# A change to a kernel

A Trainium2 kernel in Tile for eight cores. Each change is traced through the code before it is run; then its result is given, and at the end why.

## The inputs

From the reference program:

~~~python
kernel_name = 'mk_prb_d1_jaxref_r8_455eb1'
~~~

The reference program's inputs, by name, type and shape, before any split over the cores:

~~~text
L0_attn_hidden_states: bfloat16 [1, 1024, 512]
L0_attn_in_proj_w: bfloat16 [18560, 512]
L0_attn_conv_w: bfloat16 [10240, 1, 4]
L0_attn_conv_b: bfloat16 [10240]
L0_attn_dt_bias: bfloat16 [128]
L0_attn_A_log: bfloat16 [128]
L0_attn_D: bfloat16 [128]
L0_attn_norm_w: bfloat16 [8192]
L0_attn_out_proj_w: bfloat16 [512, 8192]
L0_ffn_c1_w: bfloat16 [16, 512]
L0_ffn_c2_w: bfloat16 [1792, 16]
L0_ffn_w1: bfloat16 [1792, 512]
L0_ffn_w2t: bfloat16 [1792, 512]
~~~

## The kernel

This version passes the check below. Lines that stand in the diff are not repeated here, as marked.

~~~python
import concourse.bass as bass
import concourse.tile as tile
from concourse import mybir
from concourse.kernels.custom_comms.mesh import (
    tile_mesh_allgather_device,
    tile_mesh_reducescatter_device,
)
ALL8 = ("core_a", "core_b", "hbm")
BF = mybir.dt.bfloat16
F32 = mybir.dt.float32
ACT = mybir.ActivationFunctionType
ALU = mybir.AluOpType
AX = mybir.AxisListType
P = 128
HID = 512
T = 1024
NC_ = T // P
KK = HID // P
H = 16
HD = 64
# ... lines 21 to 27 stand in the diff
        "L0_attn_A_log": (ALL8,),
        "L0_attn_D": (ALL8,),
        "L0_attn_norm_w": (ALL8,),
        "L0_attn_out_proj_w": (None, ALL8),
        "L0_ffn_c2_w": (ALL8, None),
        "L0_ffn_w1": (ALL8, None),
        "L0_ffn_w2t": (ALL8, None),
    }
def kernel(tc, ins, outs):
    nc = tc.nc
    x_d = ins["L0_attn_hidden_states"]
    w_d = ins["L0_attn_in_proj_w"]
    cw_d = ins["L0_attn_conv_w"]
    cb_d = ins["L0_attn_conv_b"]
    out = outs[0]
    pid = nc.sync.partition_id()
    with (
        tc.sbuf_pool(name="const", bufs=1) as cst,
        tc.sbuf_pool(name="raw", bufs=1) as rawp,
        tc.sbuf_pool(name="work", bufs=2) as wk,
        tc.psum_pool(name="ps", bufs=2) as ps,
    ):
        def psA(shape, name, dt=F32):
            return ps.tile(shape, dt, name=name, tag="A", bufs=3)
        def psY(shape, name):
            return ps.tile(shape, F32, name=name, tag="Y", bufs=3)
        def psT(shape, name, dt=BF):
            return ps.tile(shape, dt, name=name, tag="T", bufs=2)
        def r8(shape, name):
# ... lines 57 to 103 stand in the diff
        nc.sync.dma_start(out=wo[:], in_=ins["L0_attn_out_proj_w"].rearrange("(mb p) c -> p mb c", p=P))
        nw = cst.tile([P, 8], BF, name="nw")
        for dl in range(8):
            nc.sync.dma_start(
# ... lines 108 to 130 stand in the diff
            else:
                eng.tensor_copy(out=out, in_=in_)
        def transpose_group(srcs, dst, width=P, eng=None, rows=P):
            n = len(srcs)
            pt = psT([P, n, width], "ptr")
            for i, s in enumerate(srcs):
# ... lines 137 to 165 stand in the diff
        nc.scalar.activation(out=za[:], in_=za[:], func=ACT.Ln, bias=1.0)
        dt = cst.tile([P, NC_, H], F32, name="dt")
        nc.vector.scalar_tensor_tensor(out=dt[:], in0=z[:], scalar=0.0, in1=za[:], op0=ALU.max, op1=ALU.add)
        Ab = cst.tile([P, H], F32, name="Ab")
        nc.scalar.activation(out=Ab[:], in_=alog[:], func=ACT.Exp)
        a = cst.tile([P, NC_, H], F32, name="a")
        nc.vector.scalar_tensor_tensor(out=a[:], in0=dt[:], scalar=-1.0,
                                       in1=Ab[:].unsqueeze(1).broadcast_to([P, NC_, H]),
                                       op0=ALU.mult, op1=ALU.mult)
        abf = cst.tile([P, NC_, H], BF, name="abf")
        nc.vector.tensor_copy(out=abf[:], in_=a[:])
        cums = psA([P, 3, NC_ * H], "cums")
        af = a[:].rearrange("p c h -> p (c h)")
        nc.tensor.matmul(cums[:, 0, :], le_f[:], af, start=True, stop=True)
        nc.tensor.matmul(cums[:, 1, :], gt_f[:], af, start=True, stop=True)
# ... lines 181 to 186 stand in the diff
        nc.vector.tensor_copy(out=e_b[:], in_=edec[:, 0])
        wdec = cst.tile([P, NC_, H], BF, name="wdec")
# ... lines 189 to 284 stand in the diff
                nc.scalar.copy(out=wop[:, mb].rearrange("p q dl h -> p h dl q"),
                               in_=wo[:, mb, :].rearrange("p (h dl q) -> p h dl q", h=16, dl=8, q=8))
            for q in range(8):
                pt = psT([P, 4, P], "ptr")
                for mb in range(4):
                    nc.tensor.transpose(pt[:, mb, :], wop[:, mb, q].rearrange("p dl h -> p (dl h)"), ident[:])
                nc.vector.tensor_scalar(out=woT[:, q, :], in0=pt[:].rearrange("p a b -> p (a b)"),
                                        scalar1=nwf[:, q:q + 1], scalar2=None, op0=ALU.mult)
        def bch(t_, n=HD):
            return t_.unsqueeze(1).broadcast_to([P, n, H])
        def stage1(c):
# ... lines 296 to 309 stand in the diff
            if c < NC_ - 1:
                nc.gpsimd.tensor_tensor(out=xw, in0=xtf, in1=bch(wdec[:, c, :]), op=ALU.mult)
            nc.gpsimd.tensor_tensor(out=Dx, in0=xtf, in1=bch(dD[:]), op=ALU.mult)
            gm = psT([P, P], "gm", F32)
            nc.tensor.matmul(gm[:], BCT[:, 0, tsl], BCT[:, 1, tsl], start=True, stop=True)
            Gm = wk.tile([P, P], BF, name="Gm")
            nc.vector.tensor_tensor(out=Gm[:], in0=gm[:], in1=le_b[:], op=ALU.mult)
            nc.vector.tensor_tensor(out=L[:, c], in0=L[:, c],
                                    in1=Gm[:].unsqueeze(1).broadcast_to([P, H, P]), op=ALU.mult)
            for hf in range(2):
                gp = psA([P, 4, H, 8], "gp")
                for k in range(KK):
                    nc.tensor.matmul(gp[:].rearrange("p q h d -> p (q h d)"), xnT[:, k, tsl],
                                     wgT[:, k, hf * 4:(hf + 1) * 4, :].rearrange("p q c -> p (q c)"),
                                     start=(k == 0), stop=(k == KK - 1))
                nc.scalar.activation(out=sg[:, hf * 4:(hf + 1) * 4].rearrange("p q d h -> p q h d"),
                                     in_=gp[:], func=ACT.Silu)
            fp = psA([P, 2, INT], "fp")
# ... lines 328 to 354 stand in the diff
            u = D["Dx"]
            if c > 0:
                t1 = wk.tile([P, HD, H], BF, name="t1")
                for hf in range(2):
                    cs = psY([P, 32, H], "cs")
                    nc.tensor.matmul(cs[:].rearrange("p d h -> p (d h)"), BCT[:, 1, tsl],
                                     Sprev[:, hf * 32:(hf + 1) * 32, :].rearrange("p d h -> p (d h)"),
                                     start=True, stop=True)
                    nc.vector.tensor_tensor(out=t1[:, hf * 32:(hf + 1) * 32, :], in0=cs[:],
                                            in1=bch(e_b[:, c, :], 32), op=ALU.mult)
# ... lines 365 to 382 stand in the diff
                Yd = psY([P, 8, HD], "Yd")
                for h in range(8):
# ... lines 385 to 392 stand in the diff
            yf = D["y"][:].rearrange("p d h -> p (d h)")
# ... lines 394 to 435 stand in the diff
~~~

## The check

Each version is built for the chip and then run in the instruction-level simulator with its race detector on. The run must end, and the outputs must be finite and agree with the reference within bounds. A version can fail by a data race, a semaphore race, a deadlock, NaN or inf, wrong values, a read of memory that it has not written, or a refusal by the build. The simulator fills memory that was never written with NaN and refuses most reads of bytes that still belong to an earlier tile. Tile gives a tile its slot at its first write; tiles of one tag take their slots in the order in which the code first writes them, while other ready work may be reordered; a deadlock over slots is found when the kernel is built.

## Change 1, to the kernel above

~~~diff
--- before.py
+++ after.py
@@ -21,7 +21,7 @@
 DIN = 8192
 GRP = 1024
 INT = 224
-RPIECE = 2
+PIECES = (2, 2, 2, 1, 1)
 def input_shard_spec():
     return {
         "L0_attn_dt_bias": (ALL8,),
@@ -57,47 +57,69 @@
             return rawp.tile(shape, BF, name=name, tag="r8", bufs=5)
         xin = []
         for g in range(4):
-            t_ = r8([P, 2, HID], "xin") if False else wk.tile([P, 2, HID], BF, name="xin", bufs=4)
+            t_ = wk.tile([P, 2, HID], BF, name="xin", bufs=4)
             nc.sync.dma_start(out=t_[:], in_=x_d[0, g * 2 * P:(g + 1) * 2 * P, :].rearrange("(c p) k -> p c k", p=P))
             xin.append(t_)
         pida = nc.scalar.partition_id()
         wdc = rawp.tile([32, HID], BF, name="wdc")
         nc.scalar.dma_start(out=wdc[0:16, :], in_=w_d[bass.ds(pida * H + (2 * DIN + 2048), H), :])
         nc.scalar.dma_start(out=wdc[16:32, :], in_=ins["L0_ffn_c1_w"][:, :])
+        wb = rawp.tile([P, 2, HID], BF, name="wb")
+        for i in range(2):
+            nc.scalar.dma_start(out=wb[:, i, :], in_=w_d[bass.ds(pida * P + (2 * DIN + 1024 * i), P), :])
+        wx = r8([P, 8, HID], "wx")
+        wxsrc = w_d[bass.ds(pid * GRP + DIN, GRP), :].rearrange("(p q) k -> p q k", q=8)
+        for i in range(2):
+            nc.sync.dma_start(out=wx[:, i * 4:(i + 1) * 4], in_=wxsrc[:, i * 4:(i + 1) * 4])
+        cwx = cst.tile([P, 8, 4], BF, name="cwx")
+        cwb = cst.tile([P, 2, 4], BF, name="cwb")
+        cbb = cst.tile([P, 2], BF, name="cbb")
+        cbx = cst.tile([P, 8], BF, name="cbx")
+        onesf = cst.tile([P, P], F32, name="onesf")
+        nc.gpsimd.memset(onesf[:], 1.0)
+        onesb = cst.tile([P, P], BF, name="onesb")
+        nc.vector.memset(onesb[:], 1.0)
+        def tri(name, cmp, base, pat, mult, src, dt_):
+            f = cst.tile([P, P], dt_, name=name)
+            nc.gpsimd.affine_select(out=f[:], in_=src[:], compare_op=cmp, fill=0.0,
+                                    base=base, pattern=[[pat, P]], channel_multiplier=mult)
+            return f
+        ident = tri("identb", ALU.is_equal, 0, -1, 1, onesb, BF)
         alog = cst.tile([P, H], BF, name="alog")
         dtb = cst.tile([P, H], BF, name="dtb")
         dD = cst.tile([P, H], BF, name="dD")
         for t_, nm in ((dtb, "L0_attn_dt_bias"), (alog, "L0_attn_A_log"), (dD, "L0_attn_D")):
             nc.gpsimd.dma_start(out=t_[:], in_=ins[nm][:].unsqueeze(0).broadcast_to([P, H]))
-        wx = r8([P, 8, HID], "wx")
-        nc.scalar.dma_start(
-            out=wx[:],
-            in_=w_d[bass.ds(pida * GRP + DIN, GRP), :].rearrange("(p q) k -> p q k", q=8),
-        )
-        wb = rawp.tile([P, 2, HID], BF, name="wb")
-        nc.sync.dma_start(out=wb[:, 0, :], in_=w_d[bass.ds(pid * P + 2 * DIN, P), :])
-        nc.sync.dma_start(out=wb[:, 1, :], in_=w_d[bass.ds(pid * P + (2 * DIN + 1024), P), :])
-        cwx = cst.tile([P, 8, 4], BF, name="cwx")
-        nc.sync.dma_start(
-            out=cwx[:],
-            in_=cw_d[bass.ds(pid * GRP, GRP), 0, :].rearrange("(p q) k -> p q k", q=8),
-        )
-        cwb = cst.tile([P, 2, 4], BF, name="cwb")
-        cbb = cst.tile([P, 2], BF, name="cbb")
-        for i in range(2):
-            nc.sync.dma_start(out=cwb[:, i, :], in_=cw_d[bass.ds(pid * P + (DIN + 1024 * i), P), 0, :])
-            nc.sync.dma_start(out=cbb[:, i:i + 1], in_=cb_d[bass.ds(pid * P + (DIN + 1024 * i), P)].unsqueeze(1))
-        cbx = cst.tile([P, 8], BF, name="cbx")
-        nc.sync.dma_start(out=cbx[:], in_=cb_d[bass.ds(pid * GRP, GRP)].rearrange("(p q) -> p q", q=8))
+        le_f = tri("lef", ALU.is_ge, 0, 1, -1, onesf, F32)
+        le_b = tri("leb", ALU.is_ge, 0, 1, -1, onesb, BF)
+        gt_f = tri("gtf", ALU.is_gt, 0, -1, 1, onesf, F32)
+        gt_b = tri("gtb", ALU.is_gt, 0, -1, 1, onesb, BF)
+        mhalf = cst.tile([P, 2], F32, name="mhalf")
+        nc.gpsimd.memset(mhalf[:, 0:1], -0.5)
+        nc.gpsimd.memset(mhalf[:, 1:2], 0.5)
+        eps = cst.tile([P, 1], F32, name="eps")
+        nc.vector.memset(eps[:], 1e-5)
+        nc.scalar.preload_act_table_set("natural_log_exp_and_others")
+        leE = cst.tile([P, P, H], BF, name="leE")
+        nc.scalar.copy(out=leE[:], in_=le_b[:].unsqueeze(2).broadcast_to([P, P, H]))
         wg = r8([P, 8, HID], "wg")
         nc.sync.dma_start(
             out=wg[:],
             in_=w_d[bass.ds(pid * GRP, GRP), :].rearrange("(p q) k -> p q k", q=8),
         )
+        nc.sync.dma_start(
+            out=cwx[:],
+            in_=cw_d[bass.ds(pid * GRP, GRP), 0, :].rearrange("(p q) k -> p q k", q=8),
+        )
+        nc.sync.dma_start(out=cbx[:], in_=cb_d[bass.ds(pid * GRP, GRP)].rearrange("(p q) -> p q", q=8))
+        for i in range(2):
+            nc.sync.dma_start(out=cwb[:, i, :], in_=cw_d[bass.ds(pid * P + (DIN + 1024 * i), P), 0, :])
+            nc.sync.dma_start(out=cbb[:, i:i + 1], in_=cb_d[bass.ds(pid * P + (DIN + 1024 * i), P)].unsqueeze(1))
         w1 = rawp.tile([112, 2, HID], BF, name="w1")
         nc.sync.dma_start(out=w1[:], in_=ins["L0_ffn_w1"].rearrange("(q p) k -> p q k", q=2))
-        c2 = rawp.tile([112, 2, 16], BF, name="c2")
-        nc.sync.dma_start(out=c2[:], in_=ins["L0_ffn_c2_w"].rearrange("(q p) k -> p q k", q=2))
+        c2 = rawp.tile([112, 2, 2, 16], BF, name="c2")
+        for i in range(2):
+            nc.sync.dma_start(out=c2[:, :, i, :], in_=ins["L0_ffn_c2_w"].rearrange("(q p) k -> p q k", q=2))
         w2 = cst.tile([112, 2, HID], BF, name="w2")
         nc.sync.dma_start(out=w2[:], in_=ins["L0_ffn_w2t"].rearrange("(q p) k -> p q k", q=2))
         wo = r8([P, 4, GRP], "wo")
@@ -108,23 +130,6 @@
                 out=nw[dl * 16:(dl + 1) * 16, :],
                 in_=ins["L0_attn_norm_w"].rearrange("(h dl q) -> dl h q", h=16, dl=8)[dl],
             )
-        onesf = cst.tile([P, P], F32, name="onesf")
-        nc.gpsimd.memset(onesf[:], 1.0)
-        def tri(name, cmp, base, pat, mult):
-            f = cst.tile([P, P], F32, name=name + "f")
-            b = cst.tile([P, P], BF, name=name + "b")
-            nc.gpsimd.affine_select(out=f[:], in_=onesf[:], compare_op=cmp, fill=0.0,
-                                    base=base, pattern=[[pat, P]], channel_multiplier=mult)
-            nc.vector.tensor_copy(out=b[:], in_=f[:])
-            return f, b
-        _, ident = tri("idn", ALU.is_equal, 0, -1, 1)
-        le_f, le_b = tri("le", ALU.is_ge, 0, 1, -1)
-        gt_f, gt_b = tri("gt", ALU.is_gt, 0, -1, 1)
-        mhalf = cst.tile([P, 8], F32, name="mhalf")
-        nc.gpsimd.memset(mhalf[:], -0.5)
-        leE = cst.tile([P, P, H], BF, name="leE")
-        nc.vector.tensor_copy(out=leE[:], in_=le_b[:].unsqueeze(2).broadcast_to([P, P, H]))
-        nc.scalar.preload_act_table_set("natural_log_exp_and_others")
         def cp(eng, out, in_):
             if eng is nc.scalar:
                 nc.scalar.copy(out=out, in_=in_)
@@ -137,29 +142,67 @@
                 nc.tensor.transpose(pt[0:rows, i, :], s, ident[0:s.shape[0], 0:s.shape[0]])
             cp(eng or nc.vector, dst, pt[0:rows])
         xnT = cst.tile([P, KK, T], BF, name="xnT")
-        for c in range(NC_):
-            st = wk.tile([P, 6], F32, name="st")
-            mv = wk.tile([P, 2], F32, name="mv")
-            rs = wk.tile([P, 1], F32, name="rs")
-            xn = wk.tile([P, HID], BF, name="xn")
-            xv = xin[c // 2][:, c % 2, :]
-            nc.vector.bn_stats(out=st[:], in_=xv)
-            nc.vector.bn_aggr(out=mv[:], in_=st[:])
-            nc.gpsimd.tensor_scalar(out=rs[:], in0=mv[:, 1:2], scalar1=1e-5, scalar2=None, op0=ALU.add)
-            nc.gpsimd.tensor_tensor(out=rs[:], in0=rs[:], in1=mhalf[:, 0:1], op=ALU.pow)
-            nc.vector.tensor_scalar(out=xn[:], in0=xv, scalar1=mv[:, 0:1], scalar2=rs[:],
-                                    op0=ALU.subtract, op1=ALU.mult)
-            transpose_group([xn[:, k * P:(k + 1) * P] for k in range(KK)],
-                            xnT[:, :, c * P:(c + 1) * P], eng=nc.scalar)
+        def layernorm(g):
+            mv = wk.tile([P, 4, 2], F32, name="mv")
+            rs = wk.tile([P, 4], F32, name="rs")
+            for j in range(4):
+                c = g * 4 + j
+                st = wk.tile([P, 6], F32, name="st")
+                nc.vector.bn_stats(out=st[:], in_=xin[c // 2][:, c % 2, :])
+                nc.vector.bn_aggr(out=mv[:, j, :], in_=st[:])
+            nc.scalar.activation(out=rs[:], in_=mv[:, :, 1], func=ACT.Ln, bias=eps[:])
+            nc.scalar.activation(out=rs[:], in_=rs[:], func=ACT.Exp, scale=-0.5)
+            for j in range(4):
+                c = g * 4 + j
+                xn = wk.tile([P, HID], BF, name="xn")
+                nc.vector.tensor_scalar(out=xn[:], in0=xin[c // 2][:, c % 2, :], scalar1=mv[:, j, 0:1],
+                                        scalar2=rs[:, j:j + 1], op0=ALU.subtract, op1=ALU.mult)
+                transpose_group([xn[:, k * P:(k + 1) * P] for k in range(KK)],
+                                xnT[:, :, c * P:(c + 1) * P], eng=nc.scalar)
         wdcT = cst.tile([P, KK, 32], BF, name="wdcT")
-        transpose_group([wdc[:, k * P:(k + 1) * P] for k in range(KK)], wdcT[:], width=32)
-        zp = psA([P, NC_, H], "zp")
+        wbT = cst.tile([P, KK, 2, P], BF, name="wbT")
+        wxT = r8([P, KK, 8, P], "wxT")
+        layernorm(0)
+        for i in range(2):
+            transpose_group([wb[:, i, k * P:(k + 1) * P] for k in range(KK)], wbT[:, :, i, :], eng=nc.scalar)
+        transpose_group([wdc[:, k * P:(k + 1) * P] for k in range(KK)], wdcT[:], width=32, eng=nc.scalar)
+        layernorm(1)
+        for q in range(8):
+            transpose_group([wx[:, q, k * P:(k + 1) * P] for k in range(KK)], wxT[:, :, q, :],
+                            eng=(nc.vector if q % 2 else nc.scalar))
+        PAD = 3
+        bpre = cst.tile([P, 2, PAD + T], BF, name="bpre")
+        nc.vector.memset(bpre[:, :, 0:PAD], 0.0)
+        xpre = cst.tile([P, 8, 2, PAD + 512], BF, name="xpre")
+        nc.vector.memset(xpre[:, :, 0, 0:PAD], 0.0)
+        cwxf = cst.tile([P, 8, 4], F32, name="cwxf")
+        cwbf = cst.tile([P, 2, 4], F32, name="cwbf")
+        dgb = cst.tile([P, 2, 4, P], BF, name="dgb")
+        BCT = cst.tile([P, 2, T], BF, name="BCT")
+        Btok = cst.tile([P, NC_, P], BF, name="Btok")
+        def proj1(dst, lhs, th):
+            pp = psA([P, 512], "pp")
+            for k in range(KK):
+                nc.tensor.matmul(pp[:], lhs(k), xnT[:, k, th * 512:(th + 1) * 512],
+                                 start=(k == 0), stop=(k == KK - 1))
+            nc.scalar.copy(out=dst, in_=pp[:])
+        def proj(th):
+            t0 = th * 512
+            for i in range(2):
+                proj1(bpre[:, i, PAD + t0:PAD + t0 + 512], lambda k: wbT[:, k, i, :], th)
+            for q in range(8):
+                proj1(xpre[:, q, th, PAD:], lambda k: wxT[:, k, q, :], th)
+                if th == 0:
+                    nc.gpsimd.tensor_copy(out=xpre[:, q, 1, 0:PAD], in_=xpre[:, q, 0, 512:])
+        proj(0)
+        zp = psA([P, NC_, 32], "zp")
         for c in range(NC_):
             for k in range(KK):
-                nc.tensor.matmul(zp[:, c, :], xnT[:, k, c * P:(c + 1) * P], wdcT[:, k, 0:16],
+                nc.tensor.matmul(zp[:, c, :], xnT[:, k, c * P:(c + 1) * P], wdcT[:, k, :],
                                  start=(k == 0), stop=(k == KK - 1))
         z = cst.tile([P, NC_, H], F32, name="z")
-        nc.vector.tensor_tensor(out=z[:], in0=zp[:], in1=dtb[:].unsqueeze(1).broadcast_to([P, NC_, H]), op=ALU.add)
+        nc.vector.tensor_tensor(out=z[:], in0=zp[:, :, 0:16], in1=dtb[:].unsqueeze(1).broadcast_to([P, NC_, H]),
+                                op=ALU.add)
         za = cst.tile([P, NC_, H], F32, name="za")
         nc.vector.scalar_tensor_tensor(out=za[:], in0=z[:], scalar=-1.0, in1=z[:], op0=ALU.mult, op1=ALU.min)
         nc.scalar.activation(out=za[:], in_=za[:], func=ACT.Exp)
@@ -181,6 +224,22 @@
         nc.tensor.matmul(cums[:, 2, :], onesf[:], af, start=True, stop=True)
         edec = cst.tile([P, 3, NC_, H], F32, name="edec")
         nc.scalar.activation(out=edec[:].rearrange("p s c h -> p s (c h)"), in_=cums[:], func=ACT.Exp)
+        L = cst.tile([P, NC_, H, P], BF, name="L")
+        Rs = {}
+        def makeR(c, eng):
+            R = wk.tile([P, P, H], BF, name="R", tag="r4", bufs=4)
+            eng.tensor_tensor(out=R[:], in0=leE[:], in1=abf[:, c, :].unsqueeze(1).broadcast_to([P, P, H]),
+                              op=ALU.mult)
+            Rs[c] = R
+        for c in range(NC_):
+            makeR(c, nc.gpsimd if c in (2, 5, 7) else nc.vector)
+            R = Rs[c]
+            for b in range(4):
+                df = psY([P, 32, H], "df")
+                nc.tensor.matmul(df[:].rearrange("p i h -> p (i h)"), gt_b[:],
+                                 R[:, b * 32:(b + 1) * 32, :].rearrange("p i h -> p (i h)"), start=True, stop=True)
+                nc.scalar.activation(out=L[:, c, :, b * 32:(b + 1) * 32].rearrange("p h i -> p i h"),
+                                     in_=df[:], func=ACT.Exp)
         dtbf = cst.tile([P, NC_, H], BF, name="dtbf")
         nc.vector.tensor_copy(out=dtbf[:], in_=dt[:])
         e_b = cst.tile([P, NC_, H], BF, name="e_b")
@@ -189,96 +248,50 @@
         nc.vector.tensor_tensor(out=wdec[:], in0=edec[:, 1], in1=dt[:], op=ALU.mult)
         sdec = cst.tile([P, NC_, H], BF, name="sdec")
         nc.vector.tensor_copy(out=sdec[:], in_=edec[:, 2])
-        wxT = r8([P, KK, 8, P], "wxT")
-        for q in range(8):
-            transpose_group([wx[:, q, k * P:(k + 1) * P] for k in range(KK)], wxT[:, :, q, :])
-        wbT = cst.tile([P, KK, 2, P], BF, name="wbT")
-        for i in range(2):
-            transpose_group([wb[:, i, k * P:(k + 1) * P] for k in range(KK)], wbT[:, :, i, :])
-        L = cst.tile([P, NC_, H, P], BF, name="L")
-        for c in range(NC_):
-            R = wk.tile([P, P, H], BF, name="R", tag="r4", bufs=3)
-            nc.vector.tensor_tensor(out=R[:], in0=leE[:], in1=abf[:, c, :].unsqueeze(1).broadcast_to([P, P, H]),
-                                    op=ALU.mult)
-            for b in range(4):
-                df = psY([P, 32, H], "df")
-                nc.tensor.matmul(df[:].rearrange("p i h -> p (i h)"), gt_b[:],
-                                 R[:, b * 32:(b + 1) * 32, :].rearrange("p i h -> p (i h)"), start=True, stop=True)
-                nc.scalar.activation(out=L[:, c, :, b * 32:(b + 1) * 32].rearrange("p h i -> p i h"),
-                                     in_=df[:], func=ACT.Exp)
-        PAD = 3
-        bpre = cst.tile([P, 2, PAD + T], BF, name="bpre")
-        nc.vector.memset(bpre[:, :, 0:PAD], 0.0)
-        xpre = cst.tile([P, 8, 2, PAD + 512], BF, name="xpre")
-        nc.vector.memset(xpre[:, :, 0, 0:PAD], 0.0)
-        cwxf = cst.tile([P, 8, 4], F32, name="cwxf")
+        uhl = cst.tile([P, NC_, 2, 16], BF, name="uhl")
+        nc.vector.tensor_copy(out=uhl[:, :, 0, :], in_=zp[:, :, 16:32])
+        nc.vector.tensor_tensor(out=uhl[:, :, 1, :], in0=zp[:, :, 16:32], in1=uhl[:, :, 0, :], op=ALU.subtract)
         nc.vector.tensor_copy(out=cwxf[:], in_=cwx[:])
-        cwbf = cst.tile([P, 2, 4], F32, name="cwbf")
         nc.vector.tensor_copy(out=cwbf[:], in_=cwb[:])
-        cbbf = cst.tile([P, 2], F32, name="cbbf")
-        nc.vector.tensor_copy(out=cbbf[:], in_=cbb[:])
-        cbxf = cst.tile([P, 8], F32, name="cbxf")
-        nc.vector.tensor_copy(out=cbxf[:], in_=cbx[:])
-        dgb = cst.tile([P, 2, 4, P], BF, name="dgb")
         for i in range(2):
             for k in range(4):
                 nc.vector.tensor_scalar(out=dgb[:, i, k, :], in0=ident[:], scalar1=cwbf[:, i, k:k + 1],
                                         scalar2=None, op0=ALU.mult)
-        BCT = cst.tile([P, 2, T], BF, name="BCT")
-        Btok = cst.tile([P, NC_, P], BF, name="Btok")
-        def proj(dst, lhs, th):
-            pp = psA([P, 512], "pp")
-            for k in range(KK):
-                nc.tensor.matmul(pp[:], lhs(k), xnT[:, k, th * 512:(th + 1) * 512],
-                                 start=(k == 0), stop=(k == KK - 1))
-            nc.scalar.copy(out=dst, in_=pp[:])
-        def half(th):
+        def conv(th):
             t0 = th * 512
-            for i in range(2):
-                proj(bpre[:, i, PAD + t0:PAD + t0 + 512], lambda k: wbT[:, k, i, :], th)
-            for q in range(8):
-                proj(xpre[:, q, th, PAD:], lambda k: wxT[:, k, q, :], th)
-                if th == 0:
-                    nc.gpsimd.tensor_copy(out=xpre[:, q, 1, 0:PAD], in_=xpre[:, q, 0, 512:])
             for i in range(2):
                 pp = psA([P, 512], "pp")
                 for k in range(4):
                     nc.tensor.matmul(pp[:], dgb[:, i, k, :], bpre[:, i, t0 + k:t0 + k + 512],
                                      start=(k == 0), stop=(k == 3))
-                nc.scalar.activation(out=BCT[:, i, t0:t0 + 512], in_=pp[:], func=ACT.Silu, bias=cbbf[:, i:i + 1])
+                nc.scalar.activation(out=BCT[:, i, t0:t0 + 512], in_=pp[:], func=ACT.Silu, bias=cbb[:, i:i + 1])
             transpose_group([BCT[:, 0, t0 + c * P:t0 + (c + 1) * P] for c in range(4)],
                             Btok[:, th * 4:(th + 1) * 4, :], eng=nc.scalar)
             for q in range(8):
-                tp = wk.tile([P, 4, 512], BF, name="tp", tag="r4", bufs=3)
+                tp = wk.tile([P, 4, 512], BF, name="tp", tag="r4", bufs=4)
                 for k in range(4):
                     nc.vector.tensor_scalar(out=tp[:, k, :], in0=xpre[:, q, th, k:k + 512],
                                             scalar1=cwxf[:, q, k:k + 1], scalar2=None, op0=ALU.mult)
                 nc.vector.tensor_tensor(out=tp[:, 0:2, :], in0=tp[:, 0:2, :], in1=tp[:, 2:4, :], op=ALU.add)
-                nc.vector.tensor_tensor(out=tp[:, 0, :], in0=tp[:, 0, :], in1=tp[:, 1, :], op=ALU.add)
+                nc.gpsimd.tensor_tensor(out=tp[:, 0, :], in0=tp[:, 0, :], in1=tp[:, 1, :], op=ALU.add)
                 nc.scalar.activation(out=xpre[:, q, th, PAD:], in_=tp[:, 0, :], func=ACT.Silu,
-                                     bias=cbxf[:, q:q + 1])
-        uT = cst.tile([16, 2, T], BF, name="uT")
+                                     bias=cbx[:, q:q + 1])
+        uT = cst.tile([32, NC_, P], BF, name="uT")
         w1T = cst.tile([P, KK, 2, 112], BF, name="w1T")
-        c2T = cst.tile([16, 2, 112], BF, name="c2T")
+        c2T = cst.tile([32, 2, 112], BF, name="c2T")
         wgT = cst.tile([P, KK, 8, P], BF, name="wgT")
         woT = cst.tile([P, 8, HID], BF, name="woT")
         nwf = cst.tile([P, 8], F32, name="nwf")
         wop = r8([P, 4, 8, 8, 16], "wop")
         def gate_weights():
             for q in range(8):
-                transpose_group([wg[:, q, k * P:(k + 1) * P] for k in range(KK)], wgT[:, :, q, :], eng=nc.scalar)
+                transpose_group([wg[:, q, k * P:(k + 1) * P] for k in range(KK)], wgT[:, :, q, :], eng=nc.vector)
         def ffn_weights():
             for q in range(2):
                 transpose_group([w1[:, q, k * P:(k + 1) * P] for k in range(KK)], w1T[:, :, q, :], width=112)
-            transpose_group([c2[:, q, :] for q in range(2)], c2T[:], width=112, rows=16)
-            for th in range(2):
-                up = psA([16, 512], "up")
-                for k in range(KK):
-                    nc.tensor.matmul(up[:], wdcT[:, k, 16:32], xnT[:, k, th * 512:(th + 1) * 512],
-                                     start=(k == 0), stop=(k == KK - 1))
-                sl = slice(th * 512, (th + 1) * 512)
-                nc.scalar.copy(out=uT[:, 0, sl], in_=up[:])
-                nc.vector.tensor_tensor(out=uT[:, 1, sl], in0=up[:], in1=uT[:, 0, sl], op=ALU.subtract)
+            transpose_group([c2[:, q].rearrange("p i k -> p (i k)") for q in range(2)], c2T[:], width=112, rows=32)
+            transpose_group([uhl[:, c].rearrange("p i k -> p (i k)") for c in range(NC_)], uT[:], rows=32,
+                            eng=nc.scalar)
         def out_weights():
             nc.vector.tensor_copy(out=nwf[:], in_=nw[:])
             for mb in range(4):
@@ -296,14 +309,14 @@
             D = {}
             tsl = slice(c * P, (c + 1) * P)
             ck = r8([P, 4, GRP], "ck")
-            D["ck"] = ck
             sg = ck[:, 0].rearrange("p (q d h) -> p q d h", q=8, d=8)
             xt = ck[:, 1].rearrange("p (q d h) -> p q d h", q=8, d=8)
             Dx, xs, xw = (ck[:, i].rearrange("p (d h) -> p d h", d=HD) for i in (1, 2, 3))
             D.update(sg=sg, Dx=Dx, xs=xs, xw=xw)
             pt = psT([P, 8, H, 8], "ptx")
             for q in range(8):
-                nc.tensor.transpose(pt[:, q].rearrange("p h d -> p (h d)"), xpre[:, q, c // 4, PAD + (c % 4) * P:PAD + (c % 4 + 1) * P], ident[:])
+                nc.tensor.transpose(pt[:, q].rearrange("p h d -> p (h d)"),
+                                    xpre[:, q, c // 4, PAD + (c % 4) * P:PAD + (c % 4 + 1) * P], ident[:])
             nc.scalar.copy(out=xt.rearrange("p q d h -> p q h d"), in_=pt[:])
             xtf = xt.rearrange("p q d h -> p (q d) h")
             nc.vector.tensor_tensor(out=xs, in0=xtf, in1=bch(dtbf[:, c, :]), op=ALU.mult)
@@ -328,27 +341,20 @@
             for k in range(KK):
                 nc.tensor.matmul(fp[:, 0, :], xnT[:, k, tsl], w1T[:, k].rearrange("p q c -> p (q c)"),
                                  start=(k == 0), stop=(k == KK - 1))
-            for i in range(2):
-                nc.tensor.matmul(fp[:, 1, :], uT[:, i, tsl], c2T[:].rearrange("p q c -> p (q c)"),
-                                 start=(i == 0), stop=(i == 1))
+            nc.tensor.matmul(fp[:, 1, :], uT[:, c, :], c2T[:].rearrange("p q c -> p (q c)"),
+                             start=True, stop=True)
             mx = wk.tile([P, 7], F32, name="mx")
             iv = fp[:, 1, :].rearrange("p (b s) -> p b s", s=32)
             nc.vector.tensor_reduce(out=mx[:], in_=iv, axis=AX.X, op=ALU.max)
             mk = wk.tile([P, 7, 32], BF, name="mk")
             nc.vector.tensor_tensor(out=mk[:], in0=iv, in1=mx[:].unsqueeze(2).broadcast_to([P, 7, 32]), op=ALU.is_ge)
-            hm = wk.tile([P, INT], BF, name="hm")
+            hm = wk.tile([P, INT], BF, name="hm", bufs=3)
             nc.vector.scalar_tensor_tensor(out=hm[:], in0=fp[:, 0, :], scalar=0.0,
                                            in1=mk[:].rearrange("p b s -> p (b s)"), op0=ALU.max, op1=ALU.mult)
-            hT = wk.tile([112, 2, P], BF, name="hT")
-            transpose_group([hm[:, q * 112:(q + 1) * 112] for q in range(2)], hT[:], rows=112, eng=nc.scalar)
-            p2 = psA([P, HID], "p2")
-            for q in range(2):
-                nc.tensor.matmul(p2[:], hT[:, q, :], w2[:, q, :], start=(q == 0), stop=(q == 1))
-            p2s = wk.tile([P, HID], BF, name="p2s")
-            nc.scalar.copy(out=p2s[:], in_=p2[:])
-            D["p2s"] = p2s
+            D["hm"] = hm
             return D
-        state = {"S": None}
+        state = {"S": None, "piece": 0}
+        piece_of = [(p, j, n) for p, n in enumerate(PIECES) for j in range(n)]
         def stage2(c, D):
             tsl = slice(c * P, (c + 1) * P)
             Sprev = state["S"]
@@ -365,18 +371,18 @@
                 u = t1[:]
                 nc.vector.tensor_tensor(out=u, in0=u, in1=D["Dx"], op=ALU.add)
             if c < NC_ - 1:
-                Sd = Snew = wk.tile([P, HD, H], BF, name="Sst")
+                Snew = wk.tile([P, HD, H], BF, name="Sst")
                 if c > 0:
+                    Sd = wk.tile([P, HD, H], BF, name="Sd", bufs=1)
                     nc.gpsimd.tensor_tensor(out=Sd[:], in0=Sprev[:], in1=bch(sdec[:, c, :]), op=ALU.mult)
                 for hf in range(2):
                     dS = psY([P, 32, H], "dS")
                     hs = slice(hf * 32, (hf + 1) * 32)
                     nc.tensor.matmul(dS[:].rearrange("p d h -> p (d h)"), Btok[:, c, :],
                                      D["xw"][:, hs, :].rearrange("p d h -> p (d h)"), start=True, stop=True)
-                    if c > 0:
-                        nc.vector.tensor_tensor(out=Snew[:, hs, :], in0=dS[:], in1=Sd[:, hs, :], op=ALU.add)
-                    else:
-                        nc.vector.tensor_copy(out=Snew[:, hs, :], in_=dS[:])
+                    nc.scalar.copy(out=Snew[:, hs, :], in_=dS[:])
+                if c > 0:
+                    nc.vector.tensor_tensor(out=Snew[:], in0=Snew[:], in1=Sd[:], op=ALU.add)
                 state["S"] = Snew
             y = wk.tile([P, HD, H], BF, name="y")
             for hf in range(2):
@@ -385,8 +391,8 @@
                     nc.tensor.matmul(Yd[:, h, :], L[:, c, hf * 8 + h, :], D["xs"][:, :, hf * 8 + h],
                                      start=True, stop=True)
                 hs = slice(hf * 8, (hf + 1) * 8)
-                nc.vector.tensor_tensor(out=y[:, :, hs], in0=Yd[:].rearrange("p h d -> p d h"), in1=u[:, :, hs],
-                                        op=ALU.add)
+                nc.scalar.copy(out=y[:, :, hs].rearrange("p d h -> p h d"), in_=Yd[:])
+            nc.vector.tensor_tensor(out=y[:], in0=y[:], in1=u, op=ALU.add)
             nc.vector.tensor_tensor(out=y[:], in0=y[:], in1=D["sg"].rearrange("p q d h -> p (q d) h"), op=ALU.mult)
             D["y"] = y
         def stage3(c, D):
@@ -394,42 +400,60 @@
             sq = wk.tile([P, GRP], BF, name="sq", bufs=1)
             ssq = wk.tile([P, 1], F32, name="ssq")
             nc.scalar.activation(out=sq[:], in_=yf, func=ACT.Square, accum_out=ssq[:])
-            rr = wk.tile([P, 1], F32, name="rr")
-            nc.gpsimd.tensor_scalar(out=rr[:], in0=ssq[:], scalar1=1.0 / GRP, scalar2=1e-5, op0=ALU.mult, op1=ALU.add)
-            nc.gpsimd.tensor_tensor(out=rr[:], in0=rr[:], in1=mhalf[:, 0:1], op=ALU.pow)
+            ms = wk.tile([P, 1], F32, name="ms")
+            rr = wk.tile([P, 2], F32, name="rr")
+            nc.gpsimd.tensor_scalar(out=ms[:], in0=ssq[:], scalar1=1.0 / GRP, scalar2=1e-5, op0=ALU.mult, op1=ALU.add)
+            nc.gpsimd.tensor_tensor(out=rr[:], in0=ms[:].broadcast_to([P, 2]), in1=mhalf[:], op=ALU.pow)
             yT = wk.tile([P, 8, P], BF, name="yT")
             transpose_group([yf[:, q * P:(q + 1) * P] for q in range(8)], yT[:], eng=nc.scalar)
+            hs = wk.tile([P, INT], BF, name="hs")
+            nc.vector.tensor_scalar(out=hs[:], in0=D["hm"][:], scalar1=rr[:, 1:2], scalar2=None, op0=ALU.mult)
+            hT = wk.tile([112, 2, P], BF, name="hT")
+            transpose_group([hs[:, q * 112:(q + 1) * 112] for q in range(2)], hT[:], rows=112, eng=nc.scalar)
             p1 = psA([P, HID], "p1")
             for q in range(8):
-                nc.tensor.matmul(p1[:], yT[:, q, :], woT[:, q, :], start=(q == 0), stop=(q == 7))
-            j = c % RPIECE
+                nc.tensor.matmul(p1[:], yT[:, q, :], woT[:, q, :], start=(q == 0), stop=False)
+            for q in range(2):
+                nc.tensor.matmul(p1[:], hT[:, q, :], w2[:, q, :], start=False, stop=(q == 1))
+            pc, j, n = piece_of[c]
             if j == 0:
-                state["part"] = wk.tile([P, RPIECE, HID], BF, name="part")
+                state["part"] = wk.tile([P, n, HID], BF, name="part", bufs=3)
             part = state["part"]
-            nc.vector.scalar_tensor_tensor(out=part[:, j, :], in0=p1[:], scalar=rr[:], in1=D["p2s"][:],
-                                           op0=ALU.mult, op1=ALU.add)
-            if j == RPIECE - 1:
-                c0 = c - j
-                xr = wk.tile([P, RPIECE, HID], BF, name="xin", bufs=4)
-                nc.sync.dma_start(out=xr[:], in_=x_d[0, c0 * P:(c0 + RPIECE) * P, :].rearrange("(c p) k -> p c k", p=P))
-                mine = wk.tile([P, RPIECE, HID // 8], BF, name="mine")
-                tile_mesh_reducescatter_device(
-                    tc, mine[:], part[:], "R p c (S f) -> S p c f", replica_groups=[list(range(8))])
-                every = wk.tile([P, RPIECE, 8, HID // 8], BF, name="every")
-                tile_mesh_allgather_device(
-                    tc, every[:], mine[:], "R p c f -> S p c R f", replica_groups=[list(range(8))])
-                fin = every[:].rearrange("p c r f -> p c (r f)")
-                nc.vector.tensor_tensor(out=fin, in0=fin, in1=xr[:], op=ALU.add)
-                nc.sync.dma_start(
-                    out=out[0, c0 * P:(c0 + RPIECE) * P, :].rearrange("(c p) m -> p c m", p=P), in_=fin)
-        half(0)
+            nc.scalar.activation(out=part[:, j, :], in_=p1[:], func=ACT.Copy, scale=rr[:, 0:1])
+            return (c - j, n, part) if j == n - 1 else None
+        def reduce_piece(c0, n, part):
+            xr = wk.tile([P, n, HID], BF, name="xin", bufs=4)
+            nc.sync.dma_start(out=xr[:], in_=x_d[0, c0 * P:(c0 + n) * P, :].rearrange("(c p) k -> p c k", p=P))
+            mine = wk.tile([P, n, HID // 8], BF, name="mine")
+            tile_mesh_reducescatter_device(
+                tc, mine[:], part[:], "R p c (S f) -> S p c f", replica_groups=[list(range(8))])
+            return c0, n, mine, xr
+        def gather_piece(c0, n, mine, xr):
+            every = wk.tile([P, n, 8, HID // 8], BF, name="every")
+            tile_mesh_allgather_device(
+                tc, every[:], mine[:], "R p c f -> S p c R f", replica_groups=[list(range(8))])
+            fin = every[:].rearrange("p c r f -> p c (r f)")
+            nc.vector.tensor_tensor(out=fin, in0=fin, in1=xr[:], op=ALU.add)
+            nc.sync.dma_start(
+                out=out[0, c0 * P:(c0 + n) * P, :].rearrange("(c p) m -> p c m", p=P), in_=fin)
+        proj(1)
+        conv(0)
         ffn_weights()
         gate_weights()
-        half(1)
+        conv(1)
         out_weights()
-        Ds = {0: stage1(0)}
-        for c in range(NC_):
-            if c + 1 < NC_:
-                Ds[c + 1] = stage1(c + 1)
-            stage2(c, Ds[c])
-            stage3(c, Ds.pop(c))
+        with tc.manual_schedule(engines={mybir.EngineType.Pool}):
+            Ds = {0: stage1(0), 1: stage1(1)}
+            red = gat = None
+            for c in range(NC_):
+                stage2(c, Ds[c])
+                if red:
+                    gat = reduce_piece(*red)
+                    red = None
+                if c + 2 < NC_:
+                    Ds[c + 2] = stage1(c + 2)
+                if gat:
+                    gather_piece(*gat)
+                    gat = None
+                red = stage3(c, Ds.pop(c))
+            gather_piece(*reduce_piece(*red))
~~~

### Trace

1. Hunks in order.
 - `RPIECE` becomes `PIECES = (2, 2, 2, 1, 1)`.
 - Loads are reordered. `onesb`, `eps` and a two-column `mhalf` appear. `tri` makes one tile per call. `c2` becomes [112,2,2,16].
 - The layernorm handles four chunks at a time through Ln and Exp. The `wb`, `wdc` and `wx` transposes and `proj(0)` move up.
 - `zp` becomes [P,8,32]. The `R` loop moves and tag `r4` goes from 3 to 4 bufs. `uhl` is new.
 - `cbbf` and `cbxf` go. `uT` becomes [32,8,P] and `c2T` [32,2,112].
 - `hm` takes bufs=3 and `p2s` goes. `Sd` is a separate tile with bufs=1.
 - `ms`, `hs` and a wider `rr` are new. `part` takes bufs=3.
 - `reduce_piece` and `gather_piece` are split, under `manual_schedule` for Pool.

2. Pieces. `piece_of` is (0,0,2),(0,1,2),(1,0,2),(1,1,2),(2,0,2),(2,1,2),(3,0,1),(4,0,1). At c=1 `stage3` returns (0,2,part), and c=2 reduces and gathers it. At c=6 it returns (6,1,part), consumed at c=7. At c=7 it returns (7,1,part), consumed after the loop. Rows 0..7 are each stored once.

3. Can tag `r8` with 5 slots deadlock? First writes run `wx`, `wg`, `wo`, `wxT`, `wop`, then `ck`0. `wx` is finally read by its transposes, before `ck`0. `wg` is finished in `gate_weights`. `wo` is finished in `out_weights`. `wxT` is finished in `proj(1)`, and `wop` in `out_weights`. At c=0 the live ones are 0, 1 and 2; at c=5 they are 5, 6 and 7. Every release comes earlier in the code.

4. Other rings. `hm` at c=0 holds chunks 0, 1 and 2 in 3 slots; chunk 3 is written at c=1, after `stage3(0)` read chunk 0. `Sst` at c takes the slot of c-2, last read in `stage2(c-1)`. `Sd` with one slot is read by the vector add of the same stage before the next gpsimd write. `part` gets three slots for at most two live pieces. No cycle appears.

5. PSUM. Tags A, Y and T take 3+3+2 = 8 banks. `zp` is 8·32·4 = 1024 bytes, `cums` 1536 bytes, and the `uT` transpose target 8·128·2 = 2048 bytes. Each fits one bank. `zp` stays live until `uhl`, with only `cums` written in tag A in between, so `pp` in `proj(1)` still finds slots. In `zp` each chunk's four matmuls finish before the next `start`, so a cleared bit costs nothing.

6. Values. `uhl` holds bf16(u) and u minus that. `uT` stacks them as 32 rows, and `c2T` repeats c2 in both halves, so one K=32 matmul gives the old sum. `rr` is ms^-0.5 and ms^0.5. `hs` = hm·ms^0.5 goes into `p1`, and the final scale multiplies by ms^-0.5, leaving hm·w2 intact. `rs` = exp(-0.5·ln(var+eps)) matches the old power.

7. First writers. `eps` is memset before the layernorm. `bpre[:, :, 0:PAD]` and `xpre[:, :, 0, 0:PAD]` are memset, and the second half's pad is copied in `proj(0)` before `conv(0)` overwrites `xpre`. That is the pre-activation value the convolution needs. `dgb` is filled before `conv`. `c2[:, :, i, :]` is loaded for both i.

8. Operand legality. All new PSUM readers are vector or scalar; no gpsimd instruction reads PSUM. `bias=cbb[:, i:i + 1]` is bf16 on ScalarE. The Trainium skill's ScalarE page allows per-partition pointer operands but does not give their dtype, so this stays open.

9. Space. New tiles are many: `r4` +4096, `part` +2048, `Sd` +2048, `hm` +448, `hs` +896, with `p2s` -2048 and `uT` -2048. The total is formed in bytes per partition, small tiles rounded to 32.
 - raw: `r8` 5·8192 = 40960, plus `wdc` 1024, `wb` 2048, `w1` 2048, `c2` 128. Sum 46208.
 - const, small constants: `cwx` 64, `cwb`+`cbb`+`cbx` 96, `onesf` 512, `onesb` 256, `ident` 256, three head vectors 96, `le`/`gt` 1536, `mhalf`+`eps` 64, `leE` 4096, `w2` 2048, `nw` 32. Sum 9056.
 - const, projection: `xnT` 8192, `wdcT` 256, `wbT` 2048, `bpre` 4128, `xpre` 16480, `cwxf`+`cwbf` 160, `dgb` 2048, `BCT` 4096, `Btok` 2048. Running 48512.
 - const, rest: `z`,`za`,`dt`,`a` 2048, `Ab` 64, `abf` 256, `edec` 1536, `L` 32768, four bf16 decays 1024, `uhl` 512, `uT` 2048, `w1T` 1792, `c2T` 448, `wgT` 8192, `woT` 8192, `nwf` 32. Sum 107424.
 - work: `xin` 8192, `mv`+`rs`+`st` 192, `xn` 2048, `r4` 16384, `Gm` 512, `mx` 64, `mk` 896, `hm` 1344, `t1` 4096, `Sst` 4096, `Sd` 2048, `y` 4096, `sq` 2048, `ssq`+`ms`+`rr` 192, `yT` 4096, `hs` 896, `hT` 1024, `part` 6144, `mine` 512, `every` 4096. Sum 62976.
 - Total 46208 + 107424 + 62976 = 216608.

10. Limit. The Trainium skill's SBUF page gives 224 KiB less 16 KiB of descriptor scratch, about 208 KiB = 212992 bytes. 216608 is over by 3616.

11. Does the same count refuse the passing kernel? Going back: work is 62976 -4096 -2048 -2048 -448 -896 -64 +2048 = 55424. Const is 107424 +2048 -512 -256 +512 -32 +64 = 109248. Raw is 46144. The sum is 210816, which fits with 2176 to spare. The growth is 5792, more than that margin. All four pools' tiles are counted; the three SBUF pools share one `with`, so none is released before another fills.

12. Weighing. Rings, pieces, PSUM and values close. The space total exceeds the stated limit on every schedule and would be met at the build, before any run. The remaining doubt is how exact "about 208 KiB" is, with the bf16 bias as a second open point. The forecast is a refusal for lack of SBUF space.

Verdict before the run: the build refuses it (chance of passing: 35 in 100).

### Result

The version was refused by the build.

~~~text
ValueError: Not enough space for pool "work" with 61.5 kb per partition, max_allocated=0 in MemoryType.SB. There was 57.8125 kb per partition left
Pool allocated at kernel.py:54
~~~

## Trying a fix

Steps 9 and 10 found this: pool "work" needs 61.5 kb, exactly the 62976 bytes of step 9, while 57.8125 kb, or 59200 bytes, are left. A repair must free 3776 bytes; the fourth slot of `r4`, set by `R` and `tp`, holds 4096.

~~~diff
--- before.py
+++ after.py
@@ -228,5 +228,5 @@
         Rs = {}
         def makeR(c, eng):
-            R = wk.tile([P, P, H], BF, name="R", tag="r4", bufs=4)
+            R = wk.tile([P, P, H], BF, name="R", tag="r4", bufs=3)
             eng.tensor_tensor(out=R[:], in0=leE[:], in1=abf[:, c, :].unsqueeze(1).broadcast_to([P, P, H]),
                               op=ALU.mult)
@@ -269,5 +269,5 @@
                             Btok[:, th * 4:(th + 1) * 4, :], eng=nc.scalar)
             for q in range(8):
-                tp = wk.tile([P, 4, 512], BF, name="tp", tag="r4", bufs=4)
+                tp = wk.tile([P, 4, 512], BF, name="tp", tag="r4", bufs=3)
                 for k in range(4):
                     nc.vector.tensor_scalar(out=tp[:, k, :], in0=xpre[:, q, th, k:k + 512],
~~~

Pool "work" falls to 58880 bytes, 57.5 kb, leaving 320 bytes. Each `R` or `tp` is finished by instructions that precede its slot's next writer, so three slots bring no cycle. The bf16 `bias=cbb[:, i:i + 1]`, the Pool order under `manual_schedule`, and any scratch the collectives allocate were hidden by the refusal and remain the risks. A pass is still more likely than not. Chance of passing: 75 in 100.

The patched version passed the check.

The run confirms that `bufs=3` on both `r4` lines fits, though it was not run on a chip. The patch cures the fault, since `work` asks for 4096 bytes less. It gives up only the fourth slot, and with it room for one more `R` or `tp` in flight. Neither line was tested alone. The `part` line's third slot is another place to save, but its 2048 bytes alone would not suffice; that was not run.

## Why change 1 failed

The deciding rule is capacity, from the build's own allocator: a pool must fit in what the pools placed before it leave of a partition. What protected these lines before the change was a smaller `work`, 55424 bytes by the trace's figures. The change adds 7552 to it, while `const` and `raw` together give back only 1760, mostly through `uT`.

On a chip. The build refuses this version, so no program exists and nothing reaches a chip.

The trace in hindsight. The forecast was right, by the real cause. Steps 9 to 11 decided it.

Step 10 is false in "over by 3616": the message's two sizes differ by 3776 bytes. The trace's own figures leave `work` 59360, 160 bytes too many; the printed lines do not say whether the limit or the `const` and `raw` sums carry that gap. It also cuts step 11's "fits with 2176 to spare" to 2016 if it applies there too, which no run shows.

The refusal settles the doubt over "about 208 KiB" for this version. The bf16 `bias=cbb[:, i:i + 1]` left open in step 8 stands in the patched version too, so this check accepts it.

To carry over. When a change adds tiles or raises `bufs` in a kernel already near the SBUF limit, add up every pool in bytes per partition, slots times padded tile size, for both the old and the new version. Compare the growth with the old version's spare space.
